# A change to a kernel

A Trainium2 kernel in raw Bass. Each change is traced through the code before it is run; then its result is given, and at the end why.

## The inputs

The reference program's inputs, by name, type and shape:

~~~text
x: float32 [1, 128, 256]
ctx_1024: float32 [1, 12544, 256]
mask_BxS2_bk1: bool [1, 12544]
mask_BxS2_ff1: float32 [1, 12544]
mask_BxSxS2_ik1: int32 [1, 128, 12544]
L0_xattn_w_kv: float32 [256, 2048]
L0_xattn_w_q: float32 [256, 1024]
L0_xattn_w_out1: float32 [1024, 256]
L0_xattn_w_out2: float32 [256, 256]
L0_xattn_gamma: float32 [256]
L0_attn_decay_logit: float32 []
L0_attn_out_scale: float32 []
L0_attn_q_scale: float32 [256]
L0_attn_k_scale: float32 [256]
L0_ffn_router_w: float32 [16, 256]
L0_ffn_router_bias: float32 [16]
L0_ffn_bank_mag: float32 [16, 256, 512]
L0_ffn_bank_freq: float32 [16, 256, 512]
L0_ffn_bank_phase: float32 [16, 512]
L0_ffn_bank_down: float32 [16, 512, 256]
L0_ffn_norm_w: float32 [256]
L1_xattn_Wq: float32 [256, 512]
L1_xattn_Wkv: float32 [256, 1024]
L1_xattn_Wo: float32 [512, 256]
L1_xattn_ln_x_g: float32 [256]
L1_xattn_ln_x_b: float32 [256]
L1_xattn_ln_l_g: float32 [256]
L1_xattn_ln_l_b: float32 [256]
L1_xattn_ln_o_g: float32 [256]
L1_xattn_ln_o_b: float32 [256]
L1_attn_ln_g: float32 [256]
L1_attn_ln_b: float32 [256]
L1_attn_mh_g: float32 [8, 64]
L1_attn_mh_b: float32 [8, 64]
L1_attn_W_up_l: float32 [512, 256]
L1_attn_b_up_l: float32 [512]
L1_attn_W_up_r: float32 [512, 256]
L1_attn_b_up_r: float32 [512]
L1_attn_W_down: float32 [256, 512]
L1_attn_b_down: float32 [256]
L1_attn_conv_w: float32 [4]
L1_attn_conv_b: float32 []
L1_attn_W_skip: float32 [512, 512]
L1_attn_b_skip: float32 [512]
L1_attn_W_i: float32 [8, 512]
L1_attn_b_i: float32 [8]
L1_attn_W_f: float32 [8, 512]
L1_attn_b_f: float32 [8]
L1_attn_W_o: float32 [512, 512]
L1_attn_b_o: float32 [512]
L1_attn_W_q: float32 [512, 512]
L1_attn_b_q: float32 [512]
L1_attn_W_k: float32 [512, 512]
L1_attn_b_k: float32 [512]
L1_attn_W_v: float32 [512, 512]
L1_attn_b_v: float32 [512]
L1_ffn_wr: float32 [256]
L1_ffn_br: float32 []
L1_ffn_W1: float32 [8, 256, 1024]
L1_ffn_b1: float32 [8, 1024]
L1_ffn_W2: float32 [8, 1024, 256]
L1_ffn_b2: float32 [8, 256]
L2_xattn_wq: float32 [256, 256]
L2_xattn_wk: float32 [256, 256]
L2_xattn_wv: float32 [256, 256]
L2_xattn_ln_gamma: float32 [256]
L2_xattn_ln_beta: float32 [256]
L2_xattn_dense_w: float32 [256, 256]
L2_xattn_dense_b: float32 [256]
L2_attn_W_qkv: float32 [256, 768]
L2_attn_W_o: float32 [256, 256]
L2_ffn_gate_w: float32 [8, 256]
L2_ffn_fc1_w: float32 [8, 1024, 256]
L2_ffn_fc1_b: float32 [8, 1, 1024]
L2_ffn_fc2_w: float32 [8, 1024, 256]
L2_ffn_fc2_b: float32 [8, 1, 256]
L3_attn_Wq: float32 [256, 256]
L3_attn_bq: float32 [256]
L3_attn_Wk: float32 [256, 256]
L3_attn_bk: float32 [256]
L3_attn_Wv: float32 [256, 256]
L3_attn_bv: float32 [256]
L3_attn_Wo: float32 [256, 256]
L3_attn_bo: float32 [256]
L3_ffn_g_info: float32 [12, 2, 256]
L3_ffn_W_qkv: float32 [256, 768]
L3_ffn_W_proj: float32 [256, 256]
L3_ffn_b_proj: float32 [256]
~~~

## The kernel

This version passes the check below. Parts that the changes do not touch are left out, as marked.

~~~python
from contextlib import ExitStack
import concourse.bass as bass
from concourse import mybir
ALU = mybir.AluOpType
ACT = mybir.ActivationFunctionType
AX = mybir.AxisListType
F32 = mybir.dt.float32
I32 = mybir.dt.int32
F32R = mybir.dt.float32r
T = 128
D = 256
DC = D // 128
S2 = 12544
CH = 896
CT = CH // 128
HALF = CH // 2
NCH = S2 // CH
ARENA = 51200
FAR = -2.0 ** 100
class Stage:
    def __init__(self, nc, name, fast=0):
        self.fast, self.arena_size = fast, ARENA - fast
        self.nc, self.name, self.ctx, self.sems = nc, name, ExitStack(), {}
# ... lines 24 to 36 left out
    def sb(self, name, shape, dt=F32):
# ... lines 38 to 54 left out
    def ps(self, name, banks=1):
        at = self.banks
        self.banks += banks
        assert self.banks <= 8, f"{self.name}: no bank for {name}"
        return self.psum[:, at, :] if banks == 1 else self.psum[:, at:at + banks, :]
    def sem(self, name):
        if name not in self.sems:
            self.sems[name] = self.nc.alloc_semaphore(f"{self.name}_{name}")
        return self.sems[name]
# ... lines 64 to 69 left out
def linker(eng, sem, base=0):
    count = [0]
    def link(ins):
        count[0] += 1
        ins.then_inc(sem, 1)
        eng.wait_ge(sem, base + count[0])
    link.count = count
    return link
def dve_moments(dve, link, src, st, mv, eps, done):
    link(dve.bn_stats(st, src))
    link(dve.bn_aggr(mv[:, 0:2], st))
    dve.tensor_scalar(mv[:, 1:2], mv[:, 1:2], eps, None, ALU.add).then_inc(done, 1)
# ... lines 82 to 87 left out
def dve_rescale(dve, link, dst, src, mv, done):
    dve_rsqrt(dve, link, mv[:, 3:4], mv[:, 2:3], mv[:, 1:2])
    dve.tensor_scalar(dst, src, mv[:, 0:1], mv[:, 3:4], ALU.subtract, ALU.mult).then_inc(done, 1)
    dve.wait_ge(done, 1)
class NormX:
    def __init__(self, s, x, ident, ps):
        self.s, self.x, self.ident, self.ps = s, x, ident, ps
        self.st, self.mv = s.sb("x_st", [128, 6]), s.sb("x_mv", [128, 4])
        self.xn, self.xnT = s.sb("xn", [128, D]), s.sb("xnT", [128, DC, T])
    def dve(self, dve, link):
        s = self.s
        dve_moments(dve, link, self.x[:, :], self.st[:, :], self.mv, 1e-5, s.sem("x_var"))
        dve.wait_ge(s.sem("x_std"), 1)
        dve_rescale(dve, link, self.xn[:, :], self.x[:, :], self.mv, s.sem("xn"))
        dve.wait_ge(s.sem("xnT_ps"), 1)
        dve.tensor_copy(self.xnT[:, :, :], self.ps[:, 0:D].rearrange("p (c t) -> p c t", c=DC)).then_inc(s.sem("xnT"), 1)
    def act(self, act):
        s = self.s
        act.wait_ge(s.sem("x_var"), 1)
        act.activation(self.mv[:, 2:3], self.mv[:, 1:2], ACT.Sqrt).then_inc(s.sem("x_std"), 1)
    def pe(self, pe):
        s = self.s
        pe.wait_ge(s.sem("xn"), 1)
        for c in range(DC):
            mm = pe.transpose(self.ps[:, c * 128:(c + 1) * 128], self.xn[:, c * 128:(c + 1) * 128], self.ident[:, :])
# ... lines 113 to 124 stand in the diff
        self.p = s.sb("ca_p", [128, self.bufs, CH])
        if split == "keys":
            self.kT_stack = s.sb("ca_kT_stack", [128, 2, 4, CH], F32R)
        if split == "both":
            self.kT_parts = [s.sb(f"ca_kT_{i}", [128, 2, DC, CH], F32R) for i in ("high", "low")]
            self.v_parts = [s.sb(f"ca_v_{i}", [128, 2, CT, D], F32R) for i in ("high", "low")]
            self.pT_parts = [s.sb(f"ca_pT_{i}", [128, 2, CT, T], F32R) for i in ("high", "low")]
        else:
            self.pT = s.sb("ca_pT", [128, 2, CT, T])
        self.acc = s.sb("ca_acc", [128, heads, width])
        self.l = s.sb("ca_l", [128, heads])
        self.mb = s.sb("ca_mb", [128, 2])
        self.negm = s.sb("ca_negm", [128, 2, heads])
# ... lines 138 to 143 left out
        if mask == "full":
            self.raw = s.sb("ca_raw", [128, 2, CH], I32)
            self.bias = s.sb("ca_bias", [128, 2, CH])
            self.sm = s.sb("ca_sm", [128, self.bufs, CH])
        self.ps_s = [s.ps(f"ca_s{i}", 2) for i in range(2)]
        self.ps_t = s.ps("ca_t", 2).rearrange("p b (t k) -> p (b t) k", k=T)
        self.ps_o = [s.ps(f"ca_o{i}") for i in range(2)]
# ... lines 151 to 156 stand in the diff
        if self.mask:
            loads.append(("bias", self.raw[:, :], self.mask_dram[:, bass.ds(chunk * CH, CH)]))
        for name, dst, src in loads:
            self.wait(sp, name if name == "bias" else name + "_low", chunk, 0)
            sp.dma_start(dst, src).then_inc(self.s.sem(name + "_in"), 16)
    def load_keys(self, sp, chunk):
        self.wait(sp, "kT_low", chunk, 0)
        for half in range(2):
            for i in range(2):
                sp.dma_start(self.kT[64 * half:64 * half + 64, i, :, :],
                             self.kT_dram[64 * i:64 * i + 64, :, bass.ds(chunk * CH, CH)]).then_inc(self.s.sem("kT_in"), 16)
    def load_half(self, sp, j, chunk):
        s = self.s
        sp.dma_start(self.v[:, j, :, :], self.v_dram[:, bass.ds(chunk * CT, CT), :]).then_inc(s.sem(f"kv_in{j}"), 16)
        sp.dma_start(self.raw[:, j, :], self.mask_dram[:, bass.ds(chunk * CH, CH)]).then_inc(s.sem(f"kv_in{j}"), 16)
    def load(self, sp, j, chunk):
# ... lines 173 to 175 left out
        if self.mask:
            sp.dma_start(self.raw[:, j, :], self.mask_dram[:, bass.ds(chunk * CH, CH)]).then_inc(s.sem(f"kv_in{j}"), 16)
    def sp(self, sp):
        s, H, U = self.s, self.H, self.U
        if self.split == "keys":
# ... lines 181 to 183 left out
            with sp.Fori(0, NCH // 2 - 1) as it:
                for j in range(2):
                    self.load_keys(sp, it * 2 + (j + 1))
                    sp.wait_ge(s.sem("pv"), it * U + (self.pre + H * (j + 1)))
                    sp.wait_ge(s.sem("bias"), it * 2 + (j + 1))
                    self.load_half(sp, j, it * 2 + (2 + j))
            self.load_keys(sp, NCH - 1)
# ... lines 191 to 198 stand in the diff
        with sp.Fori(0, NCH // 2 - 1) as it:
            for j in range(2):
                sp.wait_ge(s.sem("pv"), it * U + (self.pre + H * (j + 1)))
                if self.mask:
                    sp.wait_ge(s.sem("bias"), it * 2 + (j + 1))
                self.load(sp, j, it * 2 + (2 + j))
    def chunk(self, j, loads, number):
        return [(h, j, loads, number) for h in range(self.H)]
    def run(self, eng, step):
        def steps(base, before, units, more=0):
# ... lines 209 to 212 left out
        H, pre = self.H, self.pre
# ... lines 214 to 218 left out
    def wait(self, eng, name, base, off):
        if not isinstance(base, int) or base + off > 0:
            eng.wait_ge(self.s.sem(name), base + off)
# ... lines 222 to 244 left out
        mm.then_inc(self.s.sem("scores"), 1)
# ... lines 246 to 251 left out
    def pe_values(self, pe, base, u, h, j):
# ... lines 253 to 255 left out
        lo, hi = self.values(h)
# ... lines 257 to 264 left out
    def pe_step(self, pe, base, k, unit):
        s = self.s
        if unit(k):
            h, j, loads, number = unit(k)
            if h == 0 and j is not None:
                if self.split:
                    pe.wait_ge(s.sem("kT_low"), number + 1)
                    if self.mask == "rows":
                        pe.wait_ge(s.sem("bias"), number + 1)
# ... lines 274 to 280 left out
        if unit(u):
            h, j, loads, number = unit(u)
# ... lines 283 to 285 left out
    def pe(self, pe):
        if self.mask == "rows":
            pe.wait_ge(self.s.sem("one"), 1)
        self.run(pe, self.pe_step)
    def act_step(self, act, base, k, unit):
# ... lines 291 to 299 left out
        if unit(u):
# ... lines 301 to 306 left out
            negm = self.negm[:, new, h:h + 1]
# ... lines 308 to 310 left out
            if j is None:
                src, dst = self.ps_s[u % 2][:, 0, 0:T], p[:, 0:T]
            elif self.mask == "full":
                src, dst = self.sm[:, u % self.bufs, :], p
            else:
                src, dst = self.ps_s[u % 2][:, :, 0:HALF], p.rearrange("p (i c) -> p i c", i=2)
            act.activation(dst, src, ACT.Exp, bias=negm, accum_out=self.rs[:, q:q + 1]).then_inc(s.sem("p"), 1)
# ... lines 318 to 320 left out
            self.act_high(act, *following, unit(k)[0] - self.H // 2)
    def act_high(self, act, name, j, number, part):
        n = 64 if self.split == "keys" else 16
        act.wait_ge(self.s.sem(name + "_in"), number * n + n)
# ... lines 325 to 330 stand in the diff
            for part in range(4 if self.split == "keys" else 2):
                self.act_high(act, self.cut_names[part % len(self.cut_names)], 0, 0, part)
        self.run(act, self.act_step)
    def dve_step(self, dve, base, k, unit):
        s = self.s
        if unit(k) and self.mask == "full" and unit(k)[1] is not None:
            h, j, loads, number = unit(k)
            if h == 0:
                self.wait_chunk(dve, j, loads)
                dve.tensor_scalar(self.bias[:, j, :], self.raw[:, j, :], 1.0, self.bias_per_one,
                                  ALU.subtract, ALU.mult).then_inc(s.sem("bias"), 1)
                dve.wait_ge(s.sem("bias"), number + 1)
            self.wait(dve, "scores", base, k + 1)
# ... lines 344 to 349 left out
        if unit(m):
            j = unit(m)[1]
            if j is None:
                self.wait(dve, "scores", base, m + 1)
                src = self.ps_s[m % 2][:, 0, 0:T]
            elif self.mask == "full":
                self.wait(dve, "masked", base, m + 1)
                src = self.sm[:, m % self.bufs, :]
            else:
                self.wait(dve, "scores", base, m + 1)
                src = self.ps_s[m % 2][:, :, 0:HALF]
# ... lines 361 to 374 left out
        if self.split == "both" and unit(u):
            n = CT if unit(u)[1] is not None else 1
            self.wait(dve, "pT", base, u + 1)
            high, low = (p[:, u % 2, 0:n, :] for p in self.pT_parts)
# ... lines 379 to 386 left out
                          ALU.subtract, ALU.mult).then_inc(self.s.sem("bias"), 1)
    def following(self, unit):
# ... lines 389 to 392 left out
        h, j, loads, number = unit
# ... lines 394 to 399 left out
    def parts(self, name, j):
# ... lines 401 to 403 left out
        raw, parts = (self.kT, self.kT_parts) if name == "kT" else (self.v, self.v_parts)
        return raw[:, 0, :, :], [p[:, j, :, :] for p in parts]
    def pool_low(self, pool, name, j, number):
        raw, (high, low) = self.parts(name, j)
        n = 4 if self.split == "keys" else 1
        pool.wait_ge(self.s.sem(name + "_high"), number * n + n)
        if self.split == "keys":
            raw, high, low = raw[64:128], high[64:128], low[64:128]
        pool.tensor_tensor(low, raw, high.bitcast(F32), ALU.subtract).then_inc(self.s.sem(name + "_low"), 1)
    def pool(self, pool):
        for name in self.cut_names:
            self.pool_low(pool, name, 0, 0)
        with pool.Fori(0, NCH // 2 - 1) as it:
            for j in (1, 0):
                for name in self.cut_names:
                    self.pool_low(pool, name, j, it * 2 + (2 - j))
        for name in self.cut_names:
            self.pool_low(pool, name, 1, NCH - 1)
# ... lines 422 to 432 left out
                                 op0=ALU.mult, op1=ALU.add).then_inc(s.sem("acc"), 1)
    def dve(self, dve):
        s = self.s
        link = linker(dve, s.sem("dve_init"))
        link(dve.memset(self.acc[:, :, :], 0.0))
        link(dve.memset(self.l[:, :], 0.0))
        link(dve.memset(self.negm[:, :, :], -FAR))
        if self.mask == "rows":
            dve.tensor_scalar(self.one[:, :], self.ident[0:1, 0:T], 0.0, 1.0, ALU.mult, ALU.add).then_inc(s.sem("one"), 1)
            self.dve_bias(dve, 0, 0)
        self.run(dve, self.dve_step)
        dve.wait_ge(s.sem("sums"), NCH * self.H + self.pre)
        dve.wait_ge(s.sem("acc"), NCH * self.H + self.pre)
        link = linker(dve, s.sem("dve_end"))
        link(dve.reciprocal(self.l[:, :], self.l[:, :]))
        for h in range(self.H):
            dve.tensor_scalar(self.acc[:, h, :], self.acc[:, h, :], self.l[:, h:h + 1], None,
                              ALU.mult).then_inc(s.sem("attended"), 1)
def cols(ps, c=DC):
    return ps[:, 0:c * 128].rearrange("p (c t) -> p c t", c=c)
def finish(eng, ins, sem, n=1):
    ins.then_inc(sem, 1)
    eng.wait_ge(sem, n)
def pe_transposes(pe, ps, src, ident, n=DC):
    for c in range(n):
        mm = pe.transpose(ps[:, c * 128:(c + 1) * 128], src[:, c * 128:(c + 1) * 128], ident[:, :])
# ... lines 459 to 461 left out
        mm = pe.matmul(out, lhsT(c), rhs(c), start=(c == 0), stop=(c == n - 1))
    return mm
class WideHeads:
    HD = 64
    def __init__(self, s, H, A, prefix, ident, scale):
        self.s, self.H, self.A, self.prefix, self.ident, self.scale = s, H, A, prefix, ident, scale
        HD = self.HD
# ... lines 469 to 471 left out
        self.qk = [s.sb(f"qk_{i}", [128, H, DC, T], F32R) for i in ("high", "low")]
# ... lines 473 to 476 left out
        self.ca, self.nxT, self.nxT_sem = ca, nxT, nxT_sem
        self.banks = [ca.ps_o[1], ca.ps_o[0]]
    def sp(self, sp):
        for name, dst in (("wq", self.wq), ("wkT", self.wkT)):
            sp.dma_start(dst[:, :, :], self.A[self.prefix + name]).then_inc(self.s.sem(name + "_in"), 16)
# ... lines 482 to 486 left out
        s, H, HD = self.s, self.H, self.HD
# ... lines 488 to 508 left out
    def dve_queries(self, dve):
# ... lines 510 to 515 left out
        for g in range(self.H // 2):
            high, low = (q[:, 2 * g:2 * g + 2, :, :] for q in self.qk)
# ... lines 518 to 527 left out
    def pe_outputs(self, pe, ps):
        s, H, HD, ca = self.s, self.H, self.HD, self.ca
# ... lines 530 to 533 left out
                pe.wait_ge(s.sem("attended"), h + 1)
# ... lines 535 to 548 left out
                          stop=(g == H - 1)).then_inc(s.sem("out_ps"), 1)
# ... lines 550 to 561 left out
                act.wait_ge(s.sem("out_ps"), h - 1)
            act.activation(self.oT[:, h % 2, :], self.ca.ps_s[h % 2][0:self.HD, 1, 0:T],
                           ACT.Copy).then_inc(s.sem("oT"), 1)
class RowNorm:
    def __init__(self, s, name, eps):
        self.s, self.name, self.eps = s, name, eps
        self.st, self.mv = s.sb(name + "_st", [128, 6]), s.sb(name + "_mv", [128, 4])
    def dve(self, dve, link, dst, src):
        s = self.s
        dve_moments(dve, link, src, self.st[:, :], self.mv, self.eps, s.sem(self.name + "_var"))
        dve.wait_ge(s.sem(self.name + "_std"), 1)
        dve_rescale(dve, link, dst, src, self.mv, s.sem(self.name))
    def act(self, act):
        act.wait_ge(self.s.sem(self.name + "_var"), 1)
        act.activation(self.mv[:, 2:3], self.mv[:, 1:2], ACT.Sqrt).then_inc(self.s.sem(self.name + "_std"), 1)
def load_rows(sp, s, A, rows):
    for name, dst, src in rows:
        sp.dma_start(dst[:, :], A[src].partition_broadcast(128)).then_inc(s.sem(name + "_in"), 16)
def stage_l0_xattn(nc, A, x, ident):
# ... lines 581 to 587 stand in the diff
        nx, ny = NormX(s, x, ident, ps_a), RowNorm(s, "y", 1e-5)
        heads.use(ca, nx.xnT, s.sem("xnT"))
        block = s.block()
        @block.sync
        def _(sp):
            heads.sp(sp)
            sp.dma_start(wo2[:, :, :], A["L0_xattn_w_out2"]).then_inc(s.sem("wo2_in"), 16)
# ... lines 595 to 600 stand in the diff
            heads.pe_queries(pe)
            ca.pe(pe)
            heads.pe_outputs(pe, ps_a)
            pe.wait_ge(s.sem("h1"), 1)
# ... lines 605 to 620 left out
            link = linker(dve, s.sem("dve_steps"))
# ... lines 622 to 625 left out
            dve.wait_ge(s.sem("out_ps"), H)
# ... lines 627 to 634 left out
def stage_prepare(nc, A, x, ident):
    NT = S2 // 128
    AHEAD = 4
    W = 130
    with Stage(nc, "prep") as s:
        rows, cT = s.sb("rows", [128, AHEAD, D]), s.sb("cT", [128, AHEAD, DC, 128])
# ... lines 641 to 643 left out
        mask, eps, one = s.sb("mask", [128, NT]), s.sb("eps", [128, 3]), s.sb("one", [128, DC])
        st, mv = s.sb("st", [128, 2, 3, 6]), s.sb("mv", [128, 2, 3, 2])
# ... lines 646 to 648 left out
        xh, xn, xnT = s.sb("xh", [128, 2, D]), s.sb("xn", [128, AHEAD, D]), s.sb("xnT", [128, 2, DC, 128])
# ... lines 650 to 652 left out
        ps_k, ps_v, ps_t = ([s.ps(f"{n}{j}") for j in range(2)] for n in "kvt")
        ps_sum = s.ps("sum")
        block = s.block()
        def wait(eng, name, count):
            if not isinstance(count, int) or count > 0:
                eng.wait_ge(s.sem(name), count)
# ... lines 659 to 675 left out
                sp.dma_start(rows[:, j, :], A["ctx_rows"][:, bass.ds(tile, 1), :]).then_inc(s.sem(f"ctx_in{j}"), 16)
                sp.dma_start(cT[:, j, :, :], A["ctxT"][:, :, bass.ds(tile * 128, 128)]).then_inc(s.sem(f"ctx_in{j}"), 16)
# ... lines 678 to 757 left out
            act.wait_ge(s.sem("ones"), 3)
# ... lines 759 to 765 left out
            dve.memset(vp[:, :, :, 128:129], 1.0).then_inc(s.sem("ones"), 1)
            dve.memset(one[:, :], 1.0).then_inc(s.sem("ones"), 1)
            dve.memset(norm[:, :, 8:9], 1.0).then_inc(s.sem("ones"), 1)
# ... lines 769 to 771 left out
            dve.wait_ge(s.sem("ones"), 3)
# ... lines 773 to 832 left out
            link = linker(dve, s.sem("dve_end"))
# ... lines 834 to 848 left out
                    pool.tensor_tensor(xn[:, i, :], xn[:, i, :], b1[:, :], ALU.add).then_inc(s.sem("xn"), 1)
# ... lines 850 to 852 left out
    H = 8
    with Stage(nc, "l1x", fast=2 * (2 * DC * CH + 2 * CT * D + 2 * CT * T + H * DC * T + D + DC * T) + 2 * CH + T) as s:
        heads = WideHeads(s, H, A, "L1_xattn_", ident, WideHeads.HD ** -1.0)
        lat, latT = s.sb("lat", [128, D]), s.sb("latT", [128, DC, T])
        lat_high, lat_low = (s.sb(f"lat_{i}", [128, D], F32R) for i in ("high", "low"))
        latT_high, latT_low = (s.sb(f"latT_{i}", [128, DC, T], F32R) for i in ("high", "low"))
        ca = ContextAttention(s, H, D, heads.qt, lambda h: (0, D), A["xnT"], A["xn_rows"], ident, mask="rows",
                              mask_dram=A["mask_bk1"].partition_broadcast(1), bias_per_one=-FAR,
                              tail=((latT_high, latT_low), (lat_high, lat_low)), split="both")
# ... lines 862 to 879 left out
            pe.wait_ge(s.sem("tail"), 1)
# ... lines 881 to 895 left out
            link = linker(dve, s.sem("dve_steps"))
# ... lines 897 to 909 left out
            dve.tensor_tensor(latT_low[:, :, :], latT[:, :, :], latT_high[:, :, :].bitcast(F32), ALU.subtract).then_inc(s.sem("tail"), 1)
            ca.dve(dve)
            heads.dve_outputs(dve)
            dve.wait_ge(s.sem("out_ps"), H)
# ... lines 914 to 919 left out
def stage_l2_xattn(nc, A, x, ident):
    with Stage(nc, "l2x") as s:
# ... lines 922 to 926 left out
        att, attT, y = s.sb("att", [128, D]), s.sb("attT", [128, DC, T]), s.sb("y", [128, D])
        ps_a, ps_b, ps_c = s.ps("ps_a"), s.ps("ps_b"), s.ps("ps_c")
        nx, nq, ny = NormX(s, x, ident, ps_a), RowNorm(s, "nq", 1e-6), RowNorm(s, "ny", 1e-6)
        hm, kv = A["head_mask"], A["kv_sum"]
# ... lines 931 to 936 left out
            sp.wait_ge(s.sem("att"), DC)
# ... lines 938 to 946 left out
            pe_dense(pe, ps_b[:, 0:D], lambda c: nx.xnT[:, c, :], lambda c: wq[:, c, :]).then_inc(s.sem("q_ps"), 1)
# ... lines 948 to 965 left out
        def _(dve):
            link = linker(dve, s.sem("dve_steps"))
# ... lines 968 to 973 left out
            dve.wait_ge(s.sem("q_ps"), 1)
# ... lines 975 to 986 left out
            for c in range(DC):
                dve.tensor_tensor(att[:, c * 128:(c + 1) * 128].rearrange("p (h e) -> p h e", h=8),
                                         num[:, c, 0:128].rearrange("p (h e) -> p h e", h=8),
                                         den[:, c, :].unsqueeze(2).to_broadcast([128, 8, 16]), ALU.mult).then_inc(s.sem("att"), 1)
            dve.wait_ge(s.sem("attT_ps"), 1)
            dve.tensor_copy(attT[:, :, :], cols(ps_a)).then_inc(s.sem("attT"), 1)
            dve.wait_ge(s.sem("y_ps"), 1)
            link(dve.tensor_tensor(y[:, :], ps_b[:, 0:D], bd[:, :], ALU.add))
            ny.dve(dve, link, y[:, :], y[:, :])
            link(dve.tensor_tensor(y[:, :], y[:, :], g[:, :], ALU.mult))
# ... lines 997 to 1054 stand in the diff
    with Stage(nc, "l0a") as s:
        qk = s.sb("qk", [128, 2, DC])
        dl, osc = s.sb("dl", [128, 1]), s.sb("osc", [128, 1])
        BITS = 7
# ... lines 1059 to 1062 left out
        ps_a, ps_s, ps_y = s.ps("ps_a"), s.ps("ps_s"), s.ps("ps_y")
        nx = NormX(s, x, ident, ps_a)
# ... lines 1065 to 1091 left out
            link = linker(dve, s.sem("dve_steps"))
# ... lines 1093 to 1122 left out
class SmallHeads:
    H, HD = 16, 16
    def __init__(self, s, A, x, ident, w, bias=None, q_scale=1.0):
        self.s, self.A, self.ident, self.w_dram, self.bias_dram, self.q_scale = s, A, ident, w, bias, q_scale
        self.w = s.sb("w_qkv", [128, DC, 3 * D])
        self.bias = s.sb("b_qkv", [128, 3 * D]) if bias else None
        self.qkv = s.sb("qkv", [128, 3 * D])
        self.qkT = s.sb("qkT", [128, 4, T])
        self.qd = s.sb("qd", [128, self.H, T])
        self.ps_a, self.ps_b = s.ps("ps_a"), s.ps("ps_b")
        self.ps_h = [s.ps(f"ps_h{g}") for g in range(4)]
        self.nx = NormX(s, x, ident, self.ps_a)
    def sp(self, sp):
        sp.dma_start(self.w[:, :, :], self.A[self.w_dram]).then_inc(self.s.sem("w_qkv_in"), 16)
        if self.bias:
            sp.dma_start(self.bias[:, :], self.A[self.bias_dram].partition_broadcast(128)).then_inc(self.s.sem("b_qkv_in"), 16)
# ... lines 1139 to 1152 left out
        for lo, hi, ps in ((0, 512, self.ps_a[:, :]), (512, 768, self.ps_b[:, 0:D])):
# ... lines 1154 to 1161 left out
        pe.wait_ge(s.sem("qd"), self.H)
        for g in range(4):
            pe.matmul(self.ps_h[g][:, :], self.qkT[:, 2 + g // 2, :], self.qd[:, 4 * g:4 * g + 4, :],
                      start=True, stop=True).then_inc(s.sem("scores"), 1)
    def dve_heads(self, dve):
        s, hm = self.s, self.A["head_mask"]
# ... lines 1168 to 1171 left out
                              ALU.mult, ALU.mult).then_inc(s.sem("qd"), 1)
# ... lines 1173 to 1175 left out
    def __init__(self, s, A, x, ident, w, ps_t, ps_o, bias=None):
        self.s, self.A, self.x, self.ident, self.w_dram, self.bias_dram = s, A, x, ident, w, bias
# ... lines 1178 to 1181 left out
    def sp(self, sp):
        sp.dma_start(self.w[:, :, :], self.A[self.w_dram]).then_inc(self.s.sem("w_out_in"), 16)
        if self.bias:
            sp.dma_start(self.bias[:, :], self.A[self.bias_dram].partition_broadcast(128)).then_inc(self.s.sem("b_out_in"), 16)
    def pe(self, pe):
        s = self.s
        pe.wait_ge(s.sem("y_ready"), 1)
        pe_transposes(pe, self.ps_t, self.y, self.ident).then_inc(s.sem("yT_ps"), 1)
        pe.wait_ge(s.sem("w_out_in"), 16)
        pe.wait_ge(s.sem("yT"), 1)
        pe_dense(pe, self.ps_o[:, 0:D], lambda c: self.yT[:, c, :], lambda c: self.w[:, c, :]).then_inc(s.sem("out_ps"), 1)
    def dve(self, dve, link):
        s, x = self.s, self.x
        dve.wait_ge(s.sem("yT_ps"), 1)
        dve.tensor_copy(self.yT[:, :, :], cols(self.ps_t)).then_inc(s.sem("yT"), 1)
        if self.bias:
            dve.wait_ge(s.sem("b_out_in"), 16)
            link(dve.tensor_tensor(x[:, :], x[:, :], self.bias[:, :], ALU.add))
        dve.wait_ge(s.sem("out_ps"), 1)
        link(dve.tensor_tensor(x[:, :], x[:, :], self.ps_o[:, 0:D], ALU.add))
# ... lines 1202 to 1255 left out
    def dve(self, dve, link, src, bias=None):
        s = self.s
        for g in range(4):
            dst, gs = self.p[:, 4 * g:4 * g + 4, :], slice(4 * g, 4 * g + 4)
            a = src(g)
            if bias is not None:
                link(dve.tensor_tensor(dst, a, bias.unsqueeze(1).to_broadcast([128, 4, T]), ALU.add))
                a = dst
            link(dve.tensor_reduce(self.m[:, gs], a, AX.X, ALU.max))
            dve.tensor_tensor(dst, a, add_cols(self.m[:, gs], T), ALU.subtract).then_inc(s.sem(self.name + "_shifted"), 1)
    def act(self, act):
        s = self.s
        for g in range(4):
            act.wait_ge(s.sem(self.name + "_shifted"), g + 1)
            dst = self.p[:, 4 * g:4 * g + 4, :]
            act.activation(dst, dst, ACT.Exp).then_inc(s.sem(self.name + "_exp"), 1)
# ... lines 1272 to 1280 left out
    def pe(self, pe, ready, count):
        s, hd = self.s, self.hd
        for g in range(4):
            pe.wait_ge(ready, count(g))
            for h in range(4 * g, 4 * g + 4):
                mm = pe.transpose(hd.ps_h[g][:, (h % 4) * T:(h % 4 + 1) * T], self.p[:, h, :], hd.ident[:, :])
            mm.then_inc(s.sem("pT_ps"), 1)
        for g in range(4):
            pe.wait_ge(s.sem("pT"), g + 1)
            for h in range(4 * g, 4 * g + 4):
                mm = pe.matmul(self.ps_y[:, 16 * h:16 * h + 16], self.pT[:, h, :], hd.v(h), start=True, stop=True)
        mm.then_inc(s.sem("y_ps"), 1)
    def act(self, act):
        for g in range(4):
            act.wait_ge(self.s.sem("pT_ps"), g + 1)
            act.activation(self.pT[:, 4 * g:4 * g + 4, :], cols(self.hd.ps_h[g], 4), ACT.Copy).then_inc(self.s.sem("pT"), 1)
# ... lines 1297 to 1325 left out
            def scores(g):
                dve.wait_ge(s.sem("scores"), g + 1)
                return cols(hd.ps_h[g], 4)
# ... lines 1329 to 1419 left out
            def scores(g):
                dve.wait_ge(s.sem("scores"), g + 1)
                return cols(hd.ps_h[g], 4)
# ... lines 1423 to 1458 left out
    def sp(self, sp):
        s, A, p = self.s, self.A, self.prefix
        for j in range(2):
            self.load(sp, j, j)
            if j == 0:
                sp.dma_start(self.b1[:, :], A[p + "b1"]).then_inc(s.sem("b1_in"), 16)
                sp.dma_start(self.b2[:, :], A[p + "b2"]).then_inc(s.sem("b2_in"), 16)
        with sp.Fori(0, self.E // 2 - 1) as it:
            for j in range(2):
                sp.wait_ge(s.sem("expert_ps"), it * 2 + (j + 2))
                self.load(sp, j, it * 2 + (2 + j))
# ... lines 1470 to 1644 left out
        def wait(eng, name, count):
            if not isinstance(count, int) or count > 0:
                eng.wait_ge(s.sem(name), count)
# ... lines 1648 to 1828 left out
def stage_l1_attn(nc, A, x, ident):
    H, HD, I = 8, 64, 512
    IC = I // 128
# ... lines 1832 to 2151 left out
def stage_load(nc, A, x, ident):
    with Stage(nc, "load") as s:
# ... lines 2154 to 2159 left out
        def _(pool):
# ... lines 2161 to 2165 left out
            hm = A["head_mask"]
# ... lines 2167 to 2194 left out
def program(nc, A, stages):
    with ExitStack() as ctx:
        x = ctx.enter_context(nc.sbuf_tensor("x", [T, D], F32))
        ident = ctx.enter_context(nc.sbuf_tensor("ident", [128, 128], F32))
        A["head_mask"] = ctx.enter_context(nc.sbuf_tensor("head_mask", [128, 8], F32))
        A["causal"] = ctx.enter_context(nc.sbuf_tensor("causal", [128, 128], F32))
        A["iota16"] = ctx.enter_context(nc.sbuf_tensor("iota16", [128, 16], F32))
        A["ones"] = ctx.enter_context(nc.sbuf_tensor("ones", [128, 128], F32))
# ... lines 2203 to 2208 stand in the diff
def chunked(a, p=128):
    import numpy as np
    a = np.asarray(a)
    return np.ascontiguousarray(a.reshape(-1, p, a.shape[-1]).transpose(1, 0, 2))
def layouts(i):
    import numpy as np
# ... lines 2215 to 2220 stand in the diff
    out["L0_xattn_wv"] = chunked(w[:, 1024:])
    out["L0_xattn_wo"] = chunked(i["L0_xattn_w_out1"], 64)
    out["L0_xattn_w_out2"] = chunked(i["L0_xattn_w_out2"])
    out["L0_xattn_gamma"] = i["L0_xattn_gamma"]
# ... lines 2225 to 2239 left out
~~~

## The check

Each version is built for the chip and then run in the instruction-level simulator with its race detector on. The run must end, and the outputs must be finite and agree with the reference within bounds. A version can fail by a data race, a semaphore race, a deadlock, NaN or inf, wrong values, a read of memory that it has not written, or a refusal by the build. The simulator fills memory that was never written with NaN and refuses most reads of bytes that still belong to an earlier tile. The race detector takes semaphore waits and drains, with what follows from them, as order. Queue order serves between TensorE's matmuls and transposes, except in the row-tile case below; on another engine it does not order a compute instruction's write after an earlier compute instruction's read, whatever the distance. It also counts as data races, when nothing orders them, two engines on one PSUM bank and 32-partition quadrant, reads included; two matmuls from different row tiles of one tiling mode into one bank and quadrant; and two Pool instructions in which different Q7 cores both read or both write the same 16 partitions, the cores being counted from each operand's start partition. A wait on an engine's compute instruction covers its earlier compute instructions. Most reads of SBUF or PSUM bytes last written under another tensor's name are refused, padding included.

## Change 1, to the kernel above

~~~diff
--- before.py
+++ after.py
@@ -113,12 +113,12 @@
         mm.then_inc(s.sem("xnT_ps"), 1)
 class ContextAttention:
     def __init__(self, s, heads, width, qt, values, kT_dram, v_dram, ident, mask=None, mask_dram=None,
-                 bias_per_one=1.0e9, tail=None, split=None):
+                 bias_per_one=1.0e9, tail=None, split=None, parts_dram=None):
         self.s, self.H, self.W, self.qt, self.values = s, heads, width, qt, values
         self.kT_dram, self.v_dram, self.ident = kT_dram, v_dram, ident
         self.mask, self.mask_dram, self.bias_per_one, self.tail = mask, mask_dram, bias_per_one, tail
         self.U = 2 * heads
-        self.split = split
+        self.split, self.parts_dram = split, parts_dram
         self.kT = s.sb("ca_kT", [128, 2, 2, CH] if split == "keys" else [128, 1 if split else 2, DC, CH])
         self.v = s.sb("ca_v", [128, 1 if split == "both" else 2, CT, D])
         self.bufs = 4 if mask == "full" else 2
@@ -151,6 +151,11 @@
         self.max_lag = 1 if mask == "full" else 0
         self.t_lag, self.v_lag, self.acc_lag = (self.max_lag + i for i in (2, 3, 4))
         self.pre = heads if tail else 0
+    def store_parts(self, sp, chunk, j):
+        sp.wait_ge(self.s.sem("kT_low"), chunk + 1)
+        for i in range(2):
+            sp.dma_start(self.parts_dram[i].rearrange("(c p) k -> p c k", c=DC)[:, :, bass.ds(chunk * CH, CH)],
+                         self.kT_parts[i][:, j, :, :].bitcast(F32)).then_inc(self.s.sem("saved"), 16)
     def load_split(self, sp, chunk):
         loads = [("kT", self.kT[:, 0, :, :], self.kT_dram[:, :, bass.ds(chunk * CH, CH)]),
                  ("v", self.v[:, 0, :, :], self.v_dram[:, bass.ds(chunk * CT, CT), :])]
@@ -191,8 +196,17 @@
             return
         if self.split:
             self.load_split(sp, 0)
-            with sp.Fori(1, NCH) as it:
-                self.load_split(sp, it)
+            if self.parts_dram is None:
+                with sp.Fori(1, NCH) as it:
+                    self.load_split(sp, it)
+                return
+            with sp.Fori(0, NCH // 2 - 1) as it:
+                for j in range(2):
+                    self.load_split(sp, it * 2 + (1 + j))
+                    self.store_parts(sp, it * 2 + j, j)
+            self.load_split(sp, NCH - 1)
+            self.store_parts(sp, NCH - 2, 0)
+            self.store_parts(sp, NCH - 1, 1)
             return
         self.load(sp, 0, 0)
         self.load(sp, 1, 1)
@@ -325,6 +339,8 @@
         raw, (high, low) = self.parts(name, j)
         if self.split == "keys":
             raw, high = raw[:, part, :], high[:, part, :]
+        if name == "kT" and self.parts_dram is not None and not (isinstance(number, int) and number < 2):
+            act.wait_ge(self.s.sem("saved"), (number - 1) * 32)
         act.activation(high, raw, ACT.Copy).then_inc(self.s.sem(name + "_high"), 1)
     def act(self, act):
         if self.split:
@@ -581,7 +597,8 @@
     H = 16
     with Stage(nc, "l0x", fast=2 * (2 * DC * CH + 2 * CT * D + 2 * CT * T + H * DC * T)) as s:
         heads = WideHeads(s, H, A, "L0_xattn_", ident, WideHeads.HD ** -0.5)
-        ca = ContextAttention(s, H, D, heads.qt, lambda h: (0, D), A["ctxT"], A["ctx_rows"], ident, split="both")
+        ca = ContextAttention(s, H, D, heads.qt, lambda h: (0, D), A["ctxT"], A["ctx_rows"], ident, split="both",
+                              parts_dram=(A["ctx_high"], A["ctx_low"]))
         wo2, gam = s.sb("wo2", [128, DC, D]), s.sb("gamma", [128, D])
         h1, h1T, y = s.sb("h1", [128, D]), s.sb("h1T", [128, DC, T]), s.sb("y", [128, D])
         ps_a, ps_b = ca.ps_o[0], ca.ps_o[1]
@@ -595,6 +612,7 @@
             load_rows(sp, s, A, [("gamma", gam, "L0_xattn_gamma")])
             ca.sp(sp)
             heads.sp_outputs(sp)
+            sp.wait_ge(s.sem("saved"), NCH * 32)
         @block.tensor
         def _(pe):
             nx.pe(pe)
@@ -997,58 +1015,254 @@
             link(dve.tensor_tensor(y[:, :], y[:, :], b[:, :], ALU.add))
             link(dve.tensor_tensor(x[:, :], x[:, :], y[:, :], ALU.add))
 def stage_l3_xattn(nc, A, x, ident):
-    H = 16
-    with Stage(nc, "l3x", fast=2 * 4 * CH + 2 * H * T) as s:
-        qd = s.sb("qd", [128, H, T])
-        q_high, q_low = (s.sb(f"q_{i}", [128, H, T], F32R) for i in ("high", "low"))
-        group = lambda h: h % 8 // 4 * 2 + h // 8
-        ca = ContextAttention(s, H, 16, lambda h: [([q[:, h, :]], group(h)) for q in (q_high, q_low)],
-                              lambda h: (16 * h, 16 * h + 16), A["ctxT"], A["ctx_rows"], ident, mask="full",
-                              mask_dram=A["mask_ik1"], bias_per_one=1e9, split="keys")
-        nx = NormX(s, x, ident, ca.ps_o[0])
-        twice, rows = s.sb("twice", [128, 4, 2, 64]), s.sb("rows", [128, 4])
-        ps_q = ca.ps_o[1]
-        hm = A["head_mask"]
+    H, P, G, SEG, NS = 16, 8, 49, 14, 7
+    NEG = 954.0 * 2 ** 20
+    UNITS = 2 * NCH
+    fast = 2 * S2 + S2 + 8 * T + 2 * 2 * T + D + 2 * T
+    with Stage(nc, "l3x", fast=fast) as s:
+        kst, bias = s.sb("kst", [128, 2, S2], F32R), s.sb("bias", [128, S2], F32R)
+        qs, qb = s.sb("qs", [128, P, T], F32R), s.sb("qb", [128, 2, 2, T], F32R)
+        qh, eye = s.sb("qh", [128, D], F32R), s.sb("eye", [128, 2, T], F32R)
+        st, mv, xn = s.sb("x_st", [128, 6]), s.sb("x_mv", [128, 4]), s.sb("xn", [128, D])
+        wide = s.sb("wide", [128, P, 2, 16, 4])
+        raw = s.sb("raw", [128, 2, CH], I32)
+        v_in, v = s.sb("v_in", [128, 2, SEG, 2, 16]), s.sb("v", [128, 2, SEG, 2, 32])
+        p = s.sb("p", [128, 4, 2, 2, T])
+        junk = s.sb("junk", [128, 2, CH])
+        far, negm, rest = s.sb("far", [128, 1]), s.sb("negm", [128, 2, 2]), s.sb("rest", [128, 2, 2])
+        outT, acc, att = s.sb("outT", [128, T]), s.sb("acc", [128, H, 32]), s.sb("att", [128, H, 16])
+        ps_s = [s.ps(f"s{i}", 2) for i in range(2)]
+        ps_t = [s.ps(f"t{i}") for i in range(3)]
+        ps_o = s.ps("o")
         block = s.block()
+        def wait(eng, name, count):
+            if count > 0:
+                eng.wait_ge(s.sem(name), count)
+        def unit_of(u):
+            g, i = divmod(u, G)
+            k, odd = divmod(2 * (i - 1), 3)
+            return [(g + 1) * UNITS + k] if i > 0 and g + 1 < P and k < UNITS and odd < 2 else []
+        uses = [("queries", 0)]
+        for u in range(P * G + 4):
+            if u < P * G:
+                uses.append(("tiles", u))
+                if u % G == G - 2 and u // G + 1 < P:
+                    uses.append(("queries", u // G + 1))
+            if u % G == 3 and u > G:
+                uses.append(("turn", u // G - 1))
+        slot = {use: i % 3 for i, use in enumerate(uses)}
+        before = {use: uses[i - 3] for i, use in enumerate(uses) if i >= 3}
+        def wait_slot(pe, use):
+            if use in before:
+                kind, i = before[use]
+                name, each = {"queries": ("qb", 2), "tiles": ("p", 1), "turn": ("acc", 2)}[kind]
+                pe.wait_ge(s.sem(name), each * (i + 1))
         @block.sync
         def _(sp):
-            ca.sp(sp)
+            for j in range(2):
+                sp.dma_start(kst[3:128:4, j, :].bitcast(F32).rearrange("p (n c) -> p n c", c=T),
+                             A["ones"][0:32, :].unsqueeze(1).to_broadcast([32, S2 // T, T])).then_inc(s.sem("ones_in"), 16)
+            def keys(g, seg):
+                j, lo = g % 2, seg * SEG * T
+                for part, b in (("ctx_high", 0), ("ctx_low", 1), ("ctx_high", 2)):
+                    sp.dma_start(kst[b:128:4, j, lo:lo + SEG * T].bitcast(F32),
+                                 A[part][32 * g:32 * g + 32, lo:lo + SEG * T]).then_inc(s.sem(f"k_in{j}{seg}"), 16)
+            def values(q):
+                g, seg = divmod(q, NS)
+                wait(sp, "v", q - 1)
+                sp.dma_start(v_in[:, q % 2, :, :, :].rearrange("p t a e -> p (t a e)"),
+                             A["ctx_pairs"][:, g, seg * SEG * 32:(seg + 1) * SEG * 32]).then_inc(s.sem(f"v_in{q % 2}"), 16)
+            for seg in range(NS):
+                keys(0, seg)
+                for n in (2 * seg, 2 * seg + 1):
+                    wait(sp, "bias", n - 1)
+                    sp.dma_start(raw[:, n % 2, :], A["mask_ik1"][:, n * CH:(n + 1) * CH]).then_inc(s.sem(f"raw_in{n % 2}"), 16)
+            for seg in range(NS):
+                keys(1, seg)
+                if seg < 2:
+                    values(seg)
+            for q in range(P * NS):
+                if q + 2 < P * NS:
+                    values(q + 2)
+                if q < (P - 2) * NS:
+                    wait(sp, "tiles", (q + 1) * 7)
+                    keys(q // NS + 2, q % NS)
         @block.tensor
         def _(pe):
-            nx.pe(pe)
-            pe.wait_ge(s.sem("twice"), 4)
-            for g in range(4):
-                mm = pe.transpose(ps_q[:, g * T:(g + 1) * T], twice[:, g, :, :].rearrange("p n e -> p (n e)"), ident[:, :])
-            mm.then_inc(s.sem("q_ps"), 1)
-            pe.wait_ge(s.sem("q_low"), 1)
-            ca.pe(pe)
+            pe.wait_ge(s.sem("wide"), 1)
+            for g in range(P):
+                mm = pe.transpose(ps_s[g // 4][:, 0, (g % 4) * T:(g % 4 + 1) * T],
+                                  wide[:, g, :, :, :].rearrange("p a r b -> p (a r b)"), ident[:, :])
+                if g % 4 == 3:
+                    mm.then_inc(s.sem("q_ps"), 1)
+            pe.wait_ge(s.sem("qs"), 2)
+            pe.wait_ge(s.sem("eye"), 2)
+            pe.wait_ge(s.sem("ones_in"), 32)
+            def scores(k):
+                g, a = k // UNITS, k % 2
+                j, n = g % 2, k % UNITS // 2
+                pe.wait_ge(s.sem(f"k_in{j}{n // 2}"), (g // 2 + 1) * 48)
+                wait(pe, f"max{a}", k // 2)
+                for i in range(2):
+                    lo = n * CH + i * HALF
+                    mm = pe.matmul(ps_s[a][:, i, 0:HALF], qs[64 * a:64 * a + 64, g, :], kst[64 * a:64 * a + 64, j, lo:lo + HALF],
+                                   start=True, stop=True)
+                mm.then_inc(s.sem(f"scores{a}"), 1)
+            def queries(g):
+                b = slot["queries", g]
+                wait_slot(pe, ("queries", g))
+                pe.wait_ge(s.sem("m"), g + 1)
+                pe.transpose(ps_t[b][:, 0:T], wide[:, g, :, :, :].rearrange("p a r b -> p (a r b)"),
+                             ident[:, :]).then_inc(s.sem("qb_ps"), 1)
+            def tiles(u):
+                g, i = divmod(u, G)
+                b = slot["tiles", u]
+                wait_slot(pe, ("tiles", u))
+                pe.wait_ge(s.sem("qb"), 2 * g + 2)
+                for h in range(2):
+                    t = 2 * i + h
+                    pe.matmul(ps_t[b][:, h * 2 * T:(h + 1) * 2 * T], bias[:, t * T:(t + 1) * T],
+                              eye[:, :, :].rearrange("p a t -> p (a t)"), start=True, stop=False)
+                    mm = pe.matmul(ps_t[b][:, h * 2 * T:(h + 1) * 2 * T], kst[:, g % 2, t * T:(t + 1) * T],
+                                   qb[:, g % 2, :, :].rearrange("p a t -> p (a t)"), start=False, stop=True)
+                mm.then_inc(s.sem("tiles"), 1)
+            def values(u):
+                g, i = divmod(u, G)
+                pe.wait_ge(s.sem("v"), u // 7 + 1)
+                pe.wait_ge(s.sem("p"), u + 1)
+                if i == 0:
+                    wait(pe, "outT", g)
+                for h in range(2):
+                    for a in range(2):
+                        c = 2 * h + a
+                        mm = pe.matmul(ps_o[32 * c:32 * c + 32, 0:T], v[:, u // 7 % 2, u % 7 * 2 + h, a, :], p[:, u % 4, h, a, :],
+                                       start=(i == 0), stop=(i == G - 1))
+                mm.then_inc(s.sem("values"), 1)
+            def turn(g):
+                b = slot["turn", g]
+                wait_slot(pe, ("turn", g))
+                pe.wait_ge(s.sem("outT"), g + 1)
+                pe.transpose(ps_t[b][:, 0:T], outT[:, :], ident[:, :]).then_inc(s.sem("out_ps"), 1)
+            for k in range(UNITS):
+                scores(k)
+            queries(0)
+            for u in range(P * G + 4):
+                if u < P * G:
+                    tiles(u)
+                    for k in unit_of(u):
+                        scores(k)
+                    if u % G == G - 2 and u // G + 1 < P:
+                        queries(u // G + 1)
+                if 0 <= u - 2 < P * G:
+                    values(u - 2)
+                if u % G == 3 and u > G:
+                    turn(u // G - 1)
         @block.scalar
         def _(act):
-            nx.act(act)
-            act.wait_ge(s.sem("qd"), H)
-            act.activation(q_high[:, :, :], qd[:, :, :], ACT.Copy).then_inc(s.sem("q_high"), 1)
-            ca.act(act)
+            act.wait_ge(s.sem("x_var"), 1)
+            act.activation(mv[:, 2:3], mv[:, 1:2], ACT.Sqrt).then_inc(s.sem("x_std"), 1)
+            for i in range(2):
+                act.wait_ge(s.sem("q_ps"), i + 1)
+                act.activation(qs[:, 4 * i:4 * i + 4, :], cols(ps_s[i][:, 0, :], 4), ACT.Copy).then_inc(s.sem("qs"), 1)
+            for i in range(2):
+                act.activation(eye[:, i, :], ident[:, :], ACT.Copy).then_inc(s.sem("eye"), 1)
+            for u in range(P * G):
+                act.wait_ge(s.sem("tiles"), u + 1)
+                wait(act, "values", u - 3)
+                act.activation(p[:, u % 4, :, :, :].rearrange("p h a t -> p (h a t)"), ps_t[slot["tiles", u]][:, :],
+                               ACT.Exp).then_inc(s.sem("p"), 1)
         @block.gpsimd
         def _(pool):
-            ca.pool(pool)
+            for j in range(2):
+                pool.memset(v[:, j, :, :, 16:32], 1.0).then_inc(s.sem("v_ones"), 1)
+            for n in range(NCH):
+                pool.wait_ge(s.sem(f"raw_in{n % 2}"), (n // 2 + 1) * 16)
+                pool.tensor_scalar(bias[:, n * CH:(n + 1) * CH], raw[:, n % 2, :], NEG, -NEG, ALU.mult, ALU.add).then_inc(s.sem("bias"), 1)
+            def largest(g):
+                pool.wait_ge(s.sem("max0"), (g + 1) * NCH)
+                pool.wait_ge(s.sem("max1"), (g + 1) * NCH)
+                w = [wide[:, g, :, r, 3] for r in range(3)]
+                pool.tensor_copy(w[0].bitcast(F32R), negm[:, 0, :]).then_inc(s.sem("m_part"), 1)
+                pool.wait_ge(s.sem("m_part"), g * 3 + 1)
+                pool.tensor_tensor(rest[:, 0, :], negm[:, 0, :], w[0], ALU.subtract).then_inc(s.sem("m_part"), 1)
+                pool.wait_ge(s.sem("m_part"), g * 3 + 2)
+                pool.tensor_copy(w[1].bitcast(F32R), rest[:, 0, :]).then_inc(s.sem("m_part"), 1)
+                pool.wait_ge(s.sem("m_part"), g * 3 + 3)
+                pool.tensor_tensor(w[2], rest[:, 0, :], w[1], ALU.subtract).then_inc(s.sem("m"), 1)
+            def copy(q):
+                pool.wait_ge(s.sem(f"v_in{q % 2}"), (q // 2 + 1) * 16)
+                wait(pool, "values", (q - 1) * 7)
+                pool.tensor_copy(v[:, q % 2, :, :, 0:16], v_in[:, q % 2, :, :, :]).then_inc(s.sem("v"), 1)
+            pool.wait_ge(s.sem("wide"), 1)
+            largest(0)
+            pool.wait_ge(s.sem("v_ones"), 2)
+            copy(0)
+            for q in range(P * NS):
+                if q % NS == NS - 1 and q // NS + 1 < P:
+                    largest(q // NS + 1)
+                if q + 1 < P * NS:
+                    copy(q + 1)
         @block.vector
         def _(dve):
-            link = linker(dve, s.sem("dve_steps"))
-            nx.dve(dve, link)
-            for i in range(2):
-                for n in range(2):
-                    dve.tensor_copy(twice[:, 2 * i:2 * i + 2, n, :],
-                                    nx.xn[:, :].rearrange("p (c i e) -> p c i e", c=2, i=2)[:, :, i, :]).then_inc(s.sem("twice"), 1)
-            link(dve.tensor_tensor(rows[:, :], hm[:, 0:4], hm[:, 4:8], ALU.add))
-            dve.wait_ge(s.sem("q_ps"), 1)
-            for h in range(H):
-                dve.tensor_scalar(qd[:, h, :], ps_q[:, group(h) * T:(group(h) + 1) * T], rows[:, h % 4:h % 4 + 1], 0.25,
-                                  ALU.mult, ALU.mult).then_inc(s.sem("qd"), 1)
-            dve.wait_ge(s.sem("q_high"), 1)
-            dve.tensor_tensor(q_low[:, :, :], qd[:, :, :], q_high[:, :, :].bitcast(F32), ALU.subtract).then_inc(s.sem("q_low"), 1)
-            ca.dve(dve)
-            dve.wait_ge(s.sem("attended"), H)
-            link(dve.tensor_tensor(x[:, :], x[:, :], ca.acc[:, :, :].rearrange("p h e -> p (h e)"), ALU.add))
+            link = linker(dve, s.sem("dve"))
+            link(dve.memset(far[:, :], -FAR))
+            link(dve.memset(wide[:, :, :, :, :], 0.0))
+            link(dve.memset(qb[:, :, :, :].bitcast(F32), 0.0))
+            dve_moments(dve, link, x[:, :], st[:, :], mv, 1e-5, s.sem("x_var"))
+            dve.wait_ge(s.sem("x_std"), 1)
+            dve_rescale(dve, link, xn[:, :], x[:, :], mv, s.sem("xn"))
+            link(dve.tensor_scalar(xn[:, :], xn[:, :], 0.25, None, ALU.mult))
+            link(dve.tensor_copy(qh[:, :], xn[:, :]))
+            link(dve.tensor_tensor(xn[:, :], xn[:, :], qh[:, :].bitcast(F32), ALU.subtract))
+            split = "p (g a r) -> p g a r"
+            for b, src in ((0, qh[:, :].bitcast(F32)), (1, qh[:, :].bitcast(F32)), (2, xn[:, :])):
+                link(dve.tensor_copy(wide[:, :, :, :, b], src.rearrange(split, a=2, r=16)))
+            dve.sem_inc(s.sem("wide"), 1)
+            def largest(k):
+                g, a, n = k // UNITS, k % 2, k % UNITS // 2
+                if g == 0:
+                    dve.wait_ge(s.sem("bias"), n + 1)
+                if n == 0:
+                    wait(dve, "m", g)
+                dve.wait_ge(s.sem(f"scores{a}"), k // 2 + 1)
+                if n > 0:
+                    dve.wait_ge(s.sem(f"max{a}"), k // 2)
+                dve.tensor_tensor_reduce(junk[:, a, :].rearrange("p (i c) -> p i c", i=2), ps_s[a][:, :, 0:HALF],
+                                         bias[:, n * CH:(n + 1) * CH].bitcast(F32).rearrange("p (i c) -> p i c", i=2), -1.0,
+                                         negm[:, n % 2, a:a + 1] if n > 0 else far[:, :], ALU.add, ALU.min,
+                                         accum_out=negm[:, 1 - n % 2, a:a + 1]).then_inc(s.sem(f"max{a}"), 1)
+            def queries(g):
+                dve.wait_ge(s.sem("qb_ps"), g + 1)
+                b = slot["queries", g]
+                dve.tensor_copy(qb[0:64, g % 2, 0, :], ps_t[b][0:64, 0:T]).then_inc(s.sem("qb"), 1)
+                dve.tensor_copy(qb[64:128, g % 2, 1, :], ps_t[b][64:128, 0:T]).then_inc(s.sem("qb"), 1)
+            def turn(g):
+                b = slot["turn", g]
+                dve.wait_ge(s.sem("out_ps"), g + 1)
+                parts = ps_t[b][:, 0:T].rearrange("p (h a e) -> p h a e", h=2, a=2)
+                dve.tensor_copy(acc[:, 2 * g:2 * g + 2, :], parts[:, 0, :, :]).then_inc(s.sem("acc"), 1)
+                dve.wait_ge(s.sem("acc"), 2 * g + 1)
+                dve.tensor_tensor(acc[:, 2 * g:2 * g + 2, :], acc[:, 2 * g:2 * g + 2, :], parts[:, 1, :, :],
+                                  ALU.add).then_inc(s.sem("acc"), 1)
+            for k in range(UNITS):
+                largest(k)
+            queries(0)
+            for u in range(P * G + 4):
+                if u < P * G:
+                    for k in unit_of(u):
+                        largest(k)
+                    if u % G == G - 2 and u // G + 1 < P:
+                        queries(u // G + 1)
+                if u % G == 1 and u > G:
+                    dve.wait_ge(s.sem("values"), u - 1)
+                    dve.tensor_copy(outT[:, :], ps_o[:, 0:T]).then_inc(s.sem("outT"), 1)
+                if u % G == 3 and u > G:
+                    turn(u // G - 1)
+            dve.wait_ge(s.sem("acc"), 2 * P)
+            link = linker(dve, s.sem("dve_end"))
+            link(dve.reciprocal(att[:, :, :], acc[:, :, 16:32]))
+            link(dve.tensor_tensor(att[:, :, :], att[:, :, :], acc[:, :, 0:16], ALU.mult))
+            link(dve.tensor_tensor(x[:, :], x[:, :], att[:, :, :].rearrange("p h e -> p (h e)"), ALU.add))
 def add_cols(a, n):
     return a.unsqueeze(2).to_broadcast([a.shape[0], a.shape[1], n])
 def stage_l0_attn(nc, A, x, ident):
@@ -2203,6 +2417,8 @@
         A["kv_sum"] = ctx.enter_context(nc.sbuf_tensor("kv_sum", [128, DC, 129], F32))
         A["xn_rows"] = nc.dram_tensor("xn_rows", (128, S2 // 128, D), F32, kind="Internal").ap()
         A["att_order"] = nc.dram_tensor("att_order", (16, T, 16), F32, kind="Internal").ap()
+        A["ctx_high"] = nc.dram_tensor("ctx_high", (D, S2), F32, kind="Internal").ap()
+        A["ctx_low"] = nc.dram_tensor("ctx_low", (D, S2), F32, kind="Internal").ap()
         A["xnT"] = nc.dram_tensor("xnT", (128, DC, S2), F32, kind="Internal").ap()
         for stage in [stage_load, *stages, stage_store]:
             stage(nc, A, x, ident)
@@ -2215,6 +2431,7 @@
     i = {k: np.asarray(v) for k, v in i.items()}
     ctx = i["ctx_1024"][0]
     out = {"x": i["x"][0], "ctx_rows": chunked(ctx), "ctxT": chunked(ctx.T)}
+    out["ctx_pairs"] = ctx.reshape(-1, 128, 8, 32).transpose(1, 2, 0, 3).reshape(128, 8, -1)
     w = i["L0_xattn_w_kv"]
     out["L0_xattn_wq"] = chunked(i["L0_xattn_w_q"])
     out["L0_xattn_wkT"] = chunked(w[:, :1024].T, 64)
~~~

### Trace

1. Hunks in order.
- Constructor: new `parts_dram`.
- `store_parts`: SP waits `kT_low`, then two DMAs read `kT_parts[i][:, j]`, write DRAM, and add 16 each to `saved`.
- `sp`: loop unrolled by two, with stores interleaved.
- `act_high`: waits `saved` at `(number - 1) * 32` before writing `kT_high`.
- `stage_l0_xattn`: passes `ctx_high`/`ctx_low`; SP ends with `saved` >= `NCH * 32`.
- `stage_l3_xattn`: rewritten over `kst`, `bias`, `qs`, `qb`, `wide`, `p`, `v`, 8 PSUM banks and about forty semaphores.
- `program`: two DRAM tensors; `layouts`: `ctx_pairs`.

2. Store loop by hand, NCH = 14. SP issues load 0; it=0 gives load 1, store 0 (j=0), load 2, store 1 (j=1). it=3 gives load 7, store 6, load 8, store 7. it=5 gives load 11, store 10, load 12, store 11. Then load 13, store 12 (slot 0), store 13 (slot 1). Each chunk is stored once from slot chunk%2. The total is 14*32, which the final wait matches.

3. Can it deadlock? ACT's cut of chunk n needs load n and stores up to n-2. SP order puts store n-2 before load n, and store n-2 needs only `kT_low` >= n-1, which precedes cut n. Load n waits on the lows of chunk n-1. No cycle here.

4. Does `saved` say what ACT takes it to say? Chunk 2 overwrites slot 0, so store 0 must have finished reading. ACT waits `saved` >= (2-1)*32 = 32. Store 0 adds 16+16. Store 1 is issued after load 2, on `sp.wait_ge(self.s.sem("kT_low"), chunk + 1)`, that is >= 2. `kT_low` = 2 needs chunk 1 cut by ACT and Pool, nothing from store 0's completion. SP itself has no wait on `saved` inside the loop.

5. So before ACT stands at `saved` >= 32, four DMAs may be in flight: both of store 0 and both of store 1, all adding to the one semaphore. By the count of `saved` alone, 32 can be made of partial counts of all four. The Trainium skill's DMA page warns of exactly this: two DMAs in flight sharing one semaphore let the lower threshold pass before the first has landed, and completion is not FIFO per issuing engine. A middle trip, n = 8: the wait is 224, stores 0 to 6 make 224, and store 7 is issued on `kT_low` >= 8, which does not follow from cut 8. The same overlap may hold there, before the wait.

6. Could another wait close it? Load 2's wait on `kT_low` and `v_low` concerns ACT and Pool work only. ACT's `kT_in` >= 48 covers load 2. Pool's low cut follows ACT's high cut, so it inherits the same doubtful wait. None of these waits puts store n-1's increments after ACT's wait for store n-2. By contrast `kT_in` is clean: load n+1 is issued only after `kT_low` shows load n consumed. The suspicion stands that different increments can meet the wait, and that behind it lies a possible overwrite of `kT_parts` during the store.

7. l3x space, in words: 39680 fast. The rest is 6+4+256+1024+1792+896+1792+2048+1792+9+128+512+256 = 10515 against 11520. Fits by about 4 KB: 1005 words, 4020 bytes. Banks: 2*2+3+1 = 8.

8. Row layout. `wide[:, g, a, r, b]` transposes to partition 64a+4r+b; `kst[b:128:4]` gets rows 32g + 16a + r. b = 0,1,2 pair qh·high, qh·low, qlow·high; b = 3 pairs ones with m parts, zero until Pool writes them. `negm` is the minimum of -(score+bias), so the added term is minus the maximum. `bias` as lhsT with `eye` gives bias[t, k] on key partitions. Values agree with a softmax.

9. Ring of three `ps_t` banks: each user waits for the reader of the use three back, `qb` 2, `p` 1 or `acc` 2 each. `p[u%4]`: ACT waits `values` >= u-3, so unit u-4 is read. `ps_o`: DVE reads at u = 49(g+1)+1 after `values` >= 49(g+1), and PE's next first matmul waits `outT`. Its four outputs sit in separate quadrants with their own start flags. The two score row tiles write different banks, `ps_s[0]` and `ps_s[1]`.

10. `unit_of`: i=1 gives k 0, i=2 none, i=3 k 1, i=42 k 27; all 28 units precede i = 47, where `queries` runs. Pool at q=5 copies segment 6 after `values` 35, then `largest(1)`, so PE at u=47 meets `m` = 2. copy(7) waits `values` 42, already reached. No cycle.

11. l3x DMA semaphores: `k_in{j}{seg}` is reused only after `tiles` >= 7(q+1), when the earlier three DMAs have been waited for; `raw_in` and `v_in` are per slot, gated by `bias` n-1 and `v` q-1. `negm`: n=0 reads `far`, n=13 writes slot 0, which Pool reads; DVE waits `m` before reuse. `rest` is likewise protected through `max`. These hold.

12. Reads of `ctx_high`/`ctx_low` in l3x come after l0x's final `saved` wait, so those bytes are written under their own names, given stage order, whose lines are left out.

13. Weighing: l3x shows no printed fault. The `saved` wait in `act_high` may be met by increments of store n-2 and store n-1 without order, from chunk 2 on. That would be a property of the structure on every schedule, whereas the data overwrite would need particular timing. Forecast: the race detector refuses the semaphore wait on `saved` in l0x.

Verdict before the run: it fails with a semaphore race (chance of passing: 17 in 100).

### Result

The version passed the check. It also gave the right result on a Trainium2 chip.

## Why change 1 passed

A near version failed with a data race:

~~~text
RaceCondition: Single-core race (core 0)
WRITE(l3x_sbuf) without proper synchronization with prior op WRITE(l3x_sbuf) which is DVE instruction #4270, but this WRITE is only synchronized with DVE instructions through #4269.
[cut]
~~~

From that version to this one:

~~~diff
--- before.py
+++ after.py
@@ -1029,5 +1029,5 @@
         v_in, v = s.sb("v_in", [128, 2, SEG, 2, 16]), s.sb("v", [128, 2, SEG, 2, 32])
         p = s.sb("p", [128, 4, 2, 2, T])
-        junk = s.sb("junk", [128, CH])
+        junk = s.sb("junk", [128, 2, CH])
         far, negm, rest = s.sb("far", [128, 1]), s.sb("negm", [128, 2, 2]), s.sb("rest", [128, 2, 2])
         outT, acc, att = s.sb("outT", [128, T]), s.sb("acc", [128, H, 32]), s.sb("att", [128, H, 16])
@@ -1228,5 +1228,5 @@
                 if n > 0:
                     dve.wait_ge(s.sem(f"max{a}"), k // 2)
-                dve.tensor_tensor_reduce(junk[:, :].rearrange("p (i c) -> p i c", i=2), ps_s[a][:, :, 0:HALF],
+                dve.tensor_tensor_reduce(junk[:, a, :].rearrange("p (i c) -> p i c", i=2), ps_s[a][:, :, 0:HALF],
                                          bias[:, n * CH:(n + 1) * CH].bitcast(F32).rearrange("p (i c) -> p i c", i=2), -1.0,
                                          negm[:, n % 2, a:a + 1] if n > 0 else far[:, :], ALU.add, ALU.min,
~~~

In stage l3x the vector engine's score reductions alternate between `max0` and `max1`. Before unit k, where n > 0, it waits `dve.wait_ge(s.sem(f"max{a}"), k // 2)`, which covers unit k-2 but not k-1. A scratch row shared by both parities would therefore be rewritten with k-1 unordered. The rule, that queue order does not serve on this engine, comes from the check and the message.

The near version had that shared `junk`. Its message names a write with prior write #4270 while only #4269 is synchronized. The first such pair in the code is units 0 and 1, where n = 0 and g = 0 and no wait on `max{a}` is made, so #4270 is likely unit 0 and #4269 the instruction before it. The line `junk = s.sb("junk", [128, 2, CH])`, indexed `junk[:, a, :]`, gives each parity its own row, so the wait on `max{a}` covers the last writer. At n = 0, g = 0 neither row has an earlier writer. At n = 0, g > 0, `wait(dve, "m", g)` covers both parities of the group before, because Pool's `largest` first waits on `max0` and `max1`.

The `saved` threshold was not reported. The runs show only that no fault appeared. The lines that pace the cuts are left out, but likely about two chunks of PE work lie between store n-2 and cut n, and the store has long finished.

The trace in hindsight. Steps 5, 6 and 13 carried the wrong forecast. The observation of step 5 was: "four DMAs may be in flight: both of store 0 and both of store 1". What was assumed is that the detector must report it; the printed rules of the check do not say how it counts increments from DMAs of one issuing queue. Step 13 also called it a property "on every schedule", although step 5 said only that the stores "may" overlap.

No step visited the write to `junk`; step 7 merely counted its 1792 words. Reading `junk[:, a, :]` beside the wait on `max{a}` would have shown the tightest new order and its closing line. Step 11 covered `negm` and `rest` but not this third buffer. Step 7's sums recount correctly: 10515 of 11520 words.

To carry over. When consecutive vector-engine instructions signal alternating semaphores, check that every buffer they write, discarded outputs included, is split the same way, or that a wait or an explicit drain covers its last writer. Treat DMAs sharing a semaphore as a hazard to weigh with the waits that come before, not as a certain report.
